# A change to a kernel

A Trainium2 kernel in raw Bass. Each change is traced through the code before it is run; then its result is given, and at the end why.

## The inputs

From the reference program:

~~~python
kernel_name = 'mk_gnn_preln_d4_gnn_r32_ae6f91'
~~~

The reference program's inputs, by name, type and shape:

~~~text
x: float32 [96, 1024]
src: int32 [1536]
dst: int32 [1536]
edge_type_5: int32 [1536]
edge_weight: float32 [1536]
L0_gnn_edge_type_weights: float32 [4]
L0_gnn_wq: float32 [1024, 1024]
L0_gnn_bq: float32 [1024]
L0_gnn_wk: float32 [1024, 1024]
L0_gnn_bk: float32 [1024]
L0_gnn_wv: float32 [1024, 1024]
L0_gnn_bv: float32 [1024]
L0_gnn_wiq: float32 [1024, 1024]
L0_gnn_biq: float32 [1024]
L0_gnn_wik: float32 [1024, 1024]
L0_gnn_bik: float32 [1024]
L0_gnn_wiv: float32 [1024, 1024]
L0_gnn_biv: float32 [1024]
L0_gnn_wo: float32 [1024, 1024]
L0_gnn_bo: float32 [1024]
L1_gnn_bias: float32 [1024]
L2_gnn_W: float32 [1024, 1024]
L2_gnn_b: float32 [1024]
L3_gnn_W1: float32 [1024, 256]
L3_gnn_b1: float32 [256]
L3_gnn_W2: float32 [256, 1024]
L3_gnn_b2: float32 [1024]
~~~

## The kernel

This version passes the check below. Parts that the changes do not touch are left out, as marked.

~~~python
from contextlib import ExitStack
import concourse.bass as bass
from concourse import mybir
N = 96
D = 1024
H = 16
DH = D // H
MID = 256
E = 1536
P = 128
KT = D // P
EC = E // P
HALF = 512
ETYPES = 4
EPS = 1e-5
SCALE = DH ** -0.5
NEG = 1.0e30
TPC = 2
CW = TPC * D
LAYERS = ["q", "k", "v", "iq", "ik", "iv", "o", "W"]
CPL = KT // TPC
C_W1 = len(LAYERS) * CPL
C_W2 = C_W1 + 1
NCHUNK = C_W2 + 1
WHOLE = {0, 1, 2, 23}
SPLIT = [c for c in range(NCHUNK) if c not in WHOLE]
RAW_RING = 6
SPLIT_RING = 5
WARM_UP = 12
KEEP_BUSY = (8, 8)
def gnn_kernel(nc, x, weights, bias_t, bias_rows, b1_row, edge_cols, edge_w, edge_rows, type_w, out):
    f32, f32r, bf16, i32 = (mybir.dt.float32, mybir.dt.float32r, mybir.dt.bfloat16, mybir.dt.int32)
    ALU = mybir.AluOpType
    ACT = mybir.ActivationFunctionType
    AX = mybir.AxisListType
    ctx = ExitStack()
    with ctx:
        def sb(name, shape, dt=f32):
            return ctx.enter_context(nc.sbuf_tensor(name, shape, dt))
        def sem(name):
            return ctx.enter_context(nc.semaphore(name))
# ... lines 42 to 44 left out
        set_a, set_b, set_c = ((sb(f"{n}_hi", [P, KT, N], f32r), sb(f"{n}_lo", [P, KT, N], f32r))
                               for n in ("set_a", "set_b", "set_c"))
        parts_of = {"h": set_a, "v": set_a, "ag": set_a, "q": set_b, "attn": set_b, "ah3": set_b,
                    "k": set_c, "ah2": set_c}
        h_t = sb("h_t", [P, KT, N])
        z_t = sb("z_t", [P, KT, N])
        xa = sb("xa", [N + 1, D])
        xb = sb("xb", [N, D])
        u = sb("u", [N, D])
        y_sb = sb("y_sb", [N, D])
        arena = sb("arena", [P, 4096])
        onehot = arena[:, :].bitcast(bf16)
        dst_oh = onehot[:, 0:2304].rearrange("p (c a n) -> p c a n", c=EC, a=2)
# ... lines 58 to 63 left out
        b_l2 = arena[0:N, 0:D]
        b2_tile = arena[0:N, 3072:4096]
# ... lines 66 to 80 left out
        tw = sb("tw", [P, ETYPES])
        spa = sb("spa", [P, ETYPES])
        spb = sb("spb", [P, ETYPES])
        sp = sb("sp", [P, ETYPES])
        code = sb("code", [P, EC])
        vtmp = sb("vtmp", [P, EC])
        vtmp2 = sb("vtmp2", [P, EC])
        iota_i = sb("iota_i", [P, N], i32)
        iota = sb("iota", [P, N])
        ident = sb("ident", [P, P])
        eye_one = sb("eye_one", [N + 1, N])
        ones = sb("ones", [P, N])
        eps_t = sb("eps_t", [P, 1])
        table = sb("table", [P, 1])
        stats = sb("stats", [N, 4, 4, 6])
        mv = sb("mv", [N, 4, 2])
        std = sb("std", [N, 4])
        rstd = sb("rstd", [N, 4])
        cnt = sb("cnt", [N, 2, N])
        deg = sb("deg", [N, 2])
# ... lines 101 to 103 left out
        a2t = sb("a2t", [N, N])
# ... lines 105 to 117 left out
        ps = ctx.enter_context(nc.psum_tensor("ps", [P, 8, HALF], f32))
        def place(h):
            return 4 * (2 * (h // 8) + h % 2) + h % 8 // 2
        def y_ps(i):
            return ps[0:N, 2 * i:2 * i + 2, :]
        PARTS = [(0, MID, MID + HALF), (1, MID + HALF, D), (2, 0, MID)]
        SL = [slice(a, b) for _, a, b in PARTS]
        def part_ps(i):
            bank, a, b = PARTS[i]
            return ps[0:N, bank, 0:b - a]
# ... lines 128 to 132 left out
        S = {}
        def ev(name):
            if name not in S:
                S[name] = sem(name)
            return S[name]
        y_slot = {"q": 0, "k": 1, "v": 0, "iq": 1, "ik": 0, "iv": 1}
        block = ctx.enter_context(nc.Block())
        def raw_slot(c):
            return c % RAW_RING
        def wait_raw(eng, c):
            eng.wait_ge(raw_in[raw_slot(c)], 16 * (c // RAW_RING + 1))
        def split_index(c):
            return SPLIT.index(c)
        def columns(tile):
            return slice(0, CW) if tile is None else slice(tile * D, (tile + 1) * D)
        tr_order = ["q", "k", "v", "iq", "ik"]
        bias_of = {"q": 0, "k": 1, "v": 2, "iq": 3, "ik": 4}
        NCONST = 5 + EC
        @block.sync
        def _(sp_):
            sp_.dma_start(xa[0:N, :], x).then_inc(ev("x_in"), 16)
            for c in range(NCHUNK):
                old = c - RAW_RING
                if old >= 0:
                    if old in WHOLE:
                        sp_.wait_ge(chunk_used, old + 1)
                    else:
                        sp_.wait_ge(lo_done, TPC * (split_index(old) + 1))
                sp_.dma_start(raw[:, raw_slot(c), :], weights[c]).then_inc(raw_in[raw_slot(c)], 16)
                if c == 5:
                    sp_.dma_start(xa[N:N + 1, :], bias_rows[0:1, :]).then_inc(ev("bo_in"), 16)
                if c == 27:
                    sp_.wait_ge(ev("tr_ik"), 2)
                    sp_.dma_start(y_sb[:], bias_rows[1:2, :].partition_broadcast(N)).then_inc(ev("l1b_in"), 16)
                if c == 29:
                    sp_.wait_ge(ev("probs_tr"), 4)
                    sp_.dma_start(b_l2, bias_rows[2:3, :].partition_broadcast(N)).then_inc(ev("l2b_in"), 16)
                if c == 31:
                    sp_.wait_ge(ev("attn_mm"), 4)
                    sp_.dma_start(b2_tile, bias_rows[3:4, :].partition_broadcast(N)).then_inc(ev("b2_in"), 16)
            sp_.wait_ge(ev("result"), 2)
            sp_.dma_start(out[:, MID:D], xa[0:N, MID:D]).then_inc(ev("stored0"), 16)
            sp_.wait_ge(ev("stored0"), 16)
        @block.gpsimd
        def _(pool):
            pool.iota(iota_i[:], pattern=[[1, N]], base=0, channel_multiplier=0).then_inc(consts, 1)
            pool.memset(ident[:], 0.0).then_inc(consts, 1)
            pool.memset(later[:], 1.0).then_inc(consts, 1)
            pool.memset(eye_one[:], 0.0).then_inc(ev("eye"), 1)
            pool.wait_ge(consts, 3)
            pool.affine_select(out=ident[:], in_=ident[:], compare_op=ALU.not_equal, fill=1.0, base=0,
                               pattern=[[-1, P]], channel_multiplier=1).then_inc(consts, 1)
            pool.affine_select(out=later[:], in_=later[:], compare_op=ALU.is_gt, fill=0.0, base=0,
                               pattern=[[1, P]], channel_multiplier=-1).then_inc(consts, 1)
            pool.wait_ge(ev("eye"), 1)
            pool.affine_select(out=eye_one[:], in_=eye_one[:], compare_op=ALU.not_equal, fill=1.0, base=0,
                               pattern=[[-1, N]], channel_multiplier=1).then_inc(ev("eye"), 1)
            pool.wait_ge(ev("eye"), 2)
            pool.affine_select(out=eye_one[:], in_=eye_one[:], compare_op=ALU.is_gt, fill=1.0, base=N,
                               pattern=[[0, N]], channel_multiplier=-1).then_inc(ev("eye"), 1)
            for c in range(EC):
                pool.memset(digit[:, c:c + 1], 16.0 ** c).then_inc(consts, 1)
            pool.wait_ge(ev("ecol_f"), 1)
            step = ev("code_step")
            steps = [0]
            def chained(ins):
                steps[0] += 1
                ins.then_inc(step, 1)
                pool.wait_ge(step, steps[0])
# ... lines 202 to 229 left out
            for j in range(ETYPES):
                k = (j + 1) % ETYPES
                chained(pool.tensor_scalar(mtmp[:], cls[:], float(j), sp[0:N, k:k + 1], ALU.is_equal, ALU.mult))
                last = pool.tensor_tensor(mask[:], mask[:], mtmp[:], ALU.add)
                if j < ETYPES - 1:
                    chained(last)
            last.then_inc(ev("mask"), 1)
            for b in range(4):
                pool.wait_ge(ev("row_sum"), b + 1)
                pool.tensor_tensor(probs[:, 4 * b:4 * b + 4, :], probs[:, 4 * b:4 * b + 4, :],
                                   rs[:, 4 * b:4 * b + 4].unsqueeze(2).broadcast_to((N, 4, N)),
                                   ALU.mult).then_inc(ev("normalized"), 1)
            pool.wait_ge(ev("l2b_in"), 16)
            pool.wait_ge(ev("a2_sum"), 1)
            pool.tensor_tensor(b_l2, b_l2, a2_sum[:].broadcast_to((N, D)), ALU.mult).then_inc(ev("l2b_rows"), 1)
            pool.wait_ge(ev("l1b_in"), 16)
            for i in range(2):
                pool.wait_ge(ev("x1_part"), i + 1)
                pool.tensor_tensor(xa[0:N, SL[i]], xa[0:N, SL[i]], y_sb[:, SL[i]], ALU.add).then_inc(ev("x2_part"), 1)
            pool.wait_ge(ev("l2b_rows"), 1)
            pool.wait_ge(ev("x2"), 1)
            pool.tensor_tensor(xb[:], xa[0:N, :], b_l2, ALU.add).then_inc(ev("x2_b"), 1)
            pool.wait_ge(ev("b2_in"), 16)
            pool.wait_ge(ev("x3"), 1)
            pool.tensor_tensor(xa[0:N, :], xb[:], b2_tile, ALU.add).then_inc(ev("x3_b"), 1)
        @block.scalar
        def _(act):
            act.wait_ge(ev("eps"), 1)
            act.activation(table[:], eps_t[:], ACT.Sqrt).then_inc(ev("tables"), 1)
            act.dma_start(ecol_i[:], edge_cols).then_inc(ev("ecol_in"), 16)
            act.dma_start(erow_i[:], edge_rows).then_inc(ev("row_in"), 16)
# ... lines 261 to 264 left out
            def split(c, tile=None):
                if c in WHOLE:
                    return
                i = split_index(c)
                wait_raw(act, c)
                if i >= SPLIT_RING:
                    act.wait_ge(chunk_used, SPLIT[i - SPLIT_RING] + 1)
                s = columns(tile)
                act.activation(w_hi[:, i % SPLIT_RING, s], raw[:, raw_slot(c), s], ACT.Copy)\
                   .then_inc(hi_done, TPC if tile is None else 1)
            def evacuate(name):
                act.wait_ge(chunk_used, CPL * (LAYERS.index(name) + 1))
                i = tr_order.index(name)
                if i:
                    act.wait_ge(ev(f"tr_{tr_order[i - 1]}"), 2)
                for hf in range(2):
                    act.activation(y_sb[:, hf * HALF:(hf + 1) * HALF], y_ps(y_slot[name])[:, hf, :],
                                   ACT.Copy).then_inc(ev(f"y_{name}"), 1)
            def leading(name, src, per):
                for b in range(KT // per):
                    act.wait_ge(ev(f"{name}_t"), b + 1)
                    s = slice(per * b, per * b + per)
                    act.activation(parts_of[name][0][:, s, :], src[:, s, :], ACT.Copy).then_inc(ev(f"{name}_h"), 1)
            def leading_ps(name, tiles, per):
                for b in range(tiles // per):
                    act.wait_ge(ev(f"{name}_mm"), b + 1)
                    act.activation(parts_of[name][0][:, per * b:per * (b + 1), :],
                                   ps[:, 4 + b, 0:per * N].rearrange("p (k n) -> p k n", k=per),
                                   ACT.Copy).then_inc(ev(f"{name}_h"), 1)
            def root(i):
                act.wait_ge(ev(f"mv{i}"), 1)
                act.activation(std[:, i:i + 1], mv[:, i, 1:2], ACT.Sqrt, bias=eps_t[0:N, :]).then_inc(ev(f"std{i}"), 1)
            root(0)
            act.wait_ge(ev("row_in"), 16)
            act.activation(erow, erow_i[:], ACT.Copy).then_inc(ev("erow"), 1)
            act.wait_ge(ev("tr_h"), 2)
            act.wait_ge(ev("h_t"), 1)
            act.activation(h_t[:, 4:8, :], ps[:, 3, 0:4 * N].rearrange("p (k n) -> p k n", k=4),
                           ACT.Copy).then_inc(ev("h_t"), 1)
            leading("h", h_t, 4)
            split(2)
            split(3)
            split(4)
            split(5)
            evacuate("q")
            split(6)
            split(7)
            leading("q", z_t, 4)
            split(8)
            split(9)
            act.wait_ge(ev("neg_abs"), 1)
            act.activation(spb[:], spa[:], ACT.Exp).then_inc(ev("sp_exp"), 1)
            evacuate("k")
            split(10)
            act.wait_ge(ev("sp_exp"), 1)
            act.activation(sp[:], spb[:], ACT.Ln, bias=1.0).then_inc(ev("sp_ln"), 1)
            split(11)
            leading("k", z_t, 4)
            for c in range(12, 14):
                split(c)
            evacuate("v")
            split(14)
            split(15)
            act.wait_ge(ev("deg"), 2)
            act.activation(dsq[:], deg[:], ACT.Sqrt).then_inc(ev("dsq"), 1)
            act.wait_ge(chunk_used, 3 * CPL)
            leading("v", z_t, 4)
            for c in range(16, 18):
                split(c)
            evacuate("iq")
            act.wait_ge(ev("tables"), 1)
            act.activation(table[:], eps_t[:], ACT.Exp).then_inc(ev("tables"), 1)
            for c in range(18, 21):
                split(c)
            split(21)
            split(22)
            evacuate("ik")
            split(24)
            for b in range(4):
                act.wait_ge(ev("row_max"), b + 1)
                for k in range(4):
                    h = 4 * b + k
                    last = act.activation(probs[:, h, :], probs[:, h, :], ACT.Exp, bias=nmx[:, h:h + 1], scale=-1.0,
                                          accum_out=sm[:, h:h + 1])
                last.then_inc(ev("exps"), 1)
            split(25)
            for b in range(4):
# ... lines 352 to 354 left out
                act.activation(probs_t[:, 4 * b:4 * b + 4, :], ps[0:N, 4 + b, 0:4 * N].rearrange("p (h m) -> p h m", h=4),
                               ACT.Copy).then_inc(ev("probs_t"), 1)
            leading("attn", z_t, 2)
            split(27)
            act.wait_ge(ev("tables"), 2)
            act.activation(table[:], eps_t[:], ACT.Sqrt).then_inc(ev("tables"), 1)
            split(28)
            split(29)
            for i in range(2):
                act.wait_ge(ev("stats1"), i + 1)
                act.activation(xa[0:N, SL[i]], part_ps(i), ACT.Copy).then_inc(ev("x1_part"), 1)
            root(1)
            root(2)
            leading_ps("ah2", KT, 2)
            for c in range(30, 34):
                split(c)
            root(3)
            leading_ps("ah3", KT, 2)
            act.wait_ge(ev("hid_mm"), 1)
            act.activation(hid, ps[0:N, 3, 0:MID], ACT.Relu).then_inc(ev("hid"), 1)
            leading_ps("ag", 2, 1)
            act.wait_ge(ev("result"), 3)
            act.dma_start(out[:, 0:MID], xa[0:N, 0:MID]).then_inc(ev("stored1"), 16)
            act.wait_ge(ev("stored1"), 16)
        @block.vector
        def _(dve):
            done = sem("dve_chain")
            chain = [0]
            def link(ins):
                chain[0] += 1
                ins.then_inc(done, 1)
                dve.wait_ge(done, chain[0])
            def split(c, tile=None):
                if c in WHOLE:
                    return
                i = split_index(c)
                dve.wait_ge(hi_done, TPC * i + (TPC if tile is None else tile + 1))
                s = columns(tile)
                dve.tensor_tensor(w_lo[:, i % SPLIT_RING, s], raw[:, raw_slot(c), s],
                                  w_hi[:, i % SPLIT_RING, s].bitcast(f32), ALU.subtract)\
                   .then_inc(lo_done, TPC if tile is None else 1)
            def add_bias(name, dst, banks):
                for b in range(2):
                    dve.wait_ge(ev(f"tr_{name}"), b + 1)
                    dve.tensor_tensor(dst[:, 4 * b:4 * b + 4, :],
                                      ps[:, banks[b], 0:4 * N].rearrange("p (k n) -> p k n", k=4),
                                      bt[:, bias_of[name], 4 * b:4 * b + 4].unsqueeze(2).broadcast_to((P, 4, N)),
                                      ALU.add).then_inc(ev(f"{name}_t"), 1)
            def rest(name, src, per, blocks):
                for b in blocks:
                    dve.wait_ge(ev(f"{name}_h"), b + 1)
                    s = slice(per * b, per * b + per)
                    hi, lo = parts_of[name]
                    dve.tensor_tensor(lo[:, s, :], src[:, s, :], hi[:, s, :].bitcast(f32),
                                      ALU.subtract).then_inc(ev(f"{name}_l"), 1)
            def rest_ps(name, tiles, per):
                for b in range(tiles // per):
                    s = slice(per * b, per * (b + 1))
                    hi, lo = parts_of[name]
                    dve.wait_ge(ev(f"{name}_h"), b + 1)
                    dve.tensor_tensor(lo[:, s, :], ps[:, 4 + b, 0:per * N].rearrange("p (k n) -> p k n", k=per),
                                      hi[:, s, :].bitcast(f32), ALU.subtract).then_inc(ev(f"{name}_l"), 1)
            def bn(i, seg, xt):
                return dve.bn_stats(stats[:, i, seg, :], xt)
            def aggregate(i, nseg):
                dve.bn_aggr(mv[:, i, :], stats[:, i, 0:nseg, :]).then_inc(ev(f"mv{i}"), 1)
            def reciprocal_std(i):
                dve.wait_ge(ev(f"std{i}"), 1)
                link(dve.reciprocal(rstd[:, i:i + 1], std[:, i:i + 1]))
            dve.memset(eps_t[:], EPS).then_inc(ev("eps"), 1)
            dve.memset(ones[:], 1.0).then_inc(ev("ones"), 1)
            link(dve.memset(coef[:], 1.0))
            dve.memset(coef[0:1, :], float(N)).then_inc(ev("coef"), 1)
            dve.wait_ge(ev("x_in"), 16)
            link(bn(0, 0, xa[0:N, 0:HALF]))
            link(bn(0, 1, xa[0:N, HALF:D]))
            aggregate(0, 2)
            dve.wait_ge(consts, 1)
            link(dve.tensor_copy(iota[:], iota_i[:]))
            dve.wait_ge(ev("mv0"), 1)
            for hf in range(2):
                s = slice(hf * HALF, (hf + 1) * HALF)
                if hf:
                    reciprocal_std(0)
                    dve.wait_ge(consts, 5)
                    dve.tensor_scalar(a_s[:], ident[0:N, 0:N], rstd[:, 0:1], None, ALU.mult).then_inc(ev("scale0"), 1)
                dve.tensor_scalar(u[:, s], xa[0:N, s], mv[:, 0, 0:1], 0.0, ALU.subtract, ALU.max).then_inc(ev("h0"), 1)
            dve.wait_ge(ev("ecol_in"), 16)
            dve.tensor_copy(ecol[:], ecol_i[:]).then_inc(ev("ecol_f"), 1)
            dve.wait_ge(ev("ecol_f"), 1)
            def one_hots(oh, k):
                dve.tensor_tensor(oh[:, :, 0, :], iota[:].unsqueeze(1).broadcast_to((P, EC, N)),
                                  ecol[:, k, :].unsqueeze(2).broadcast_to((P, EC, N)),
                                  ALU.is_equal).then_inc(ev("onehots"), 1)
            dve.wait_ge(ev("tr_h"), 1)
            dve.tensor_copy(h_t[:, 0:4, :], ps[:, 2, 0:4 * N].rearrange("p (k n) -> p k n", k=4)).then_inc(ev("h_t"), 1)
            one_hots(src_oh, 0)
# ... lines 452 to 454 left out
            link(dve.tensor_scalar(spa[:], tw[:], -1.0, None, ALU.mult))
            dve.tensor_tensor(spa[:], spa[:], tw[:], ALU.min).then_inc(ev("neg_abs"), 1)
            link(dve.tensor_scalar(vtmp2[:], ecol[:, 0, :], float(N), None, ALU.mult))
            link(dve.tensor_tensor(cell[:], vtmp2[:], ecol[:, 1, :], ALU.add))
# ... lines 459 to 469 left out
            dve.tensor_scalar(n_later[:], n_later[:], 0.0, None, ALU.is_equal).then_inc(ev("last"), 1)
# ... lines 471 to 479 left out
            dve.wait_ge(ev("graph_mm"), 2)
            dve.tensor_tensor(cnt[:, 0, :], ps[0:N, 5, 0:N], ident[0:N, 0:N], ALU.add).then_inc(ev("cnt0"), 1)
            link(dve.scalar_tensor_tensor(out=cls[:], in0=ident[0:N, 0:N], scalar=0.5, in1=ps[0:N, 5, N:2 * N],
                                          op0=ALU.mult, op1=ALU.max))
            dve.tensor_scalar(mask[:], cls[:], 0.0, None, ALU.is_gt).then_inc(ev("present"), 1)
            dve.tensor_scalar(cls_i[:], cls[:].bitcast(i32), 23, 3, ALU.logical_shift_right, ALU.bitwise_and)\
               .then_inc(ev("classes"), 1)
            dve.tensor_copy(w96t[:], ps[0:N, 6, 0:N]).then_inc(ev("w96t"), 1)
            dve.wait_ge(ev("cnt0"), 1)
            dve.tensor_reduce(deg[:, 0:1], cnt[:, 0, :], AX.X, ALU.add).then_inc(ev("deg"), 1)
            add_bias("k", z_t, (4, 7))
            split(11)
            rest("k", z_t, 4, range(2))
            split(12)
            split(13)
            dve.wait_ge(ev("cnt_tr"), 1)
            link(dve.tensor_copy(cnt[:, 1, :], ps[0:N, 5, 2 * N:3 * N]))
            dve.tensor_reduce(deg[:, 1:2], cnt[:, 1, :], AX.X, ALU.add).then_inc(ev("deg"), 1)
            split(14)
            add_bias("v", z_t, (4, 7))
            split(15)
            rest("v", z_t, 4, range(2))
            dve.wait_ge(ev("dsq"), 1)
            link(dve.reciprocal(dinv[:], dsq[:]))
            for i in range(2):
                dve.tensor_scalar(half_a[:, i, :], cnt[:, i, :], dinv[:, i:i + 1], None,
                                  ALU.mult).then_inc(ev("half_a"), 1)
            dve.wait_ge(ev("sp_ln"), 1)
            link(dve.tensor_scalar(spa[:], tw[:], 0.0, None, ALU.max))
            dve.tensor_tensor(sp[:], sp[:], spa[:], ALU.add).then_inc(ev("softplus"), 1)
            for c in range(16, 19):
                split(c)
            add_bias("iq", q2t, (4, 5))
            split(19)
            dve.wait_ge(ev("half_tr"), 2)
            dve.tensor_scalar(a2t[:], ps[0:N, 7, 0:N], dinv[:, 0:1], None, ALU.mult).then_inc(ev("adjacency"), 1)
            dve.tensor_scalar(a3t[:], ps[0:N, 7, N:2 * N], dinv[:, 1:2], None, ALU.mult).then_inc(ev("adjacency"), 1)
            split(20)
# ... lines 518 to 535 left out
            dve.wait_ge(ev("iv_half"), 1)
            dve.tensor_copy(v2[:, 0:HALF], y_ps(y_slot["iv"])[:, 0, :]).then_inc(ev("v2a"), 1)
            split(25)
            dve.wait_ge(ev("iv_half"), 2)
            dve.tensor_copy(v2[:, HALF:D], y_ps(y_slot["iv"])[:, 1, :]).then_inc(ev("v2b"), 1)
            for b in range(4):
                s = slice(2 * b, 2 * b + 2)
                dve.wait_ge(ev("attn_mm"), b + 1)
                dve.tensor_tensor(z_t[:, s, :], ps[:, 4 + b, 0:2 * N].rearrange("p (k n) -> p k n", k=2),
                                  bt[:, 5, s].unsqueeze(2).broadcast_to((P, 2, N)), ALU.add).then_inc(ev("attn_t"), 1)
                if b:
                    rest("attn", z_t, 2, [b - 1])
            rest("attn", z_t, 2, [3])
            split(26)
            split(27)
            dve.wait_ge(ev("row_mm"), 1)
            dve.tensor_copy(a2_sum[:], ps[0:N, 3, 0:1]).then_inc(ev("a2_sum"), 1)
            split(28)
            split(29, 0)
            for i in range(3):
                dve.wait_ge(ev("o_part"), i + 1)
                bn(1, i, part_ps(i)).then_inc(ev("stats1"), 1)
            dve.wait_ge(ev("stats1"), 3)
            aggregate(1, 3)
            dve.wait_ge(ev("mv1"), 1)
            dve.tensor_scalar(u[:, 0:N], part_ps(2)[:, 0:N], mv[:, 1, 0:1], 0.0, ALU.subtract, ALU.max).then_inc(ev("u1"), 1)
            dve.wait_ge(ev("l1b_in"), 16)
            link(dve.tensor_tensor(xa[0:N, SL[2]], part_ps(2), y_sb[:, SL[2]], ALU.add))
            dve.wait_ge(ev("tr_u1"), 1)
            dve.tensor_copy(u1t[:], ps[0:N, 4, 0:N]).then_inc(ev("u1t"), 1)
            for i in range(2):
                dve.wait_ge(ev("x2_part"), i + 1)
                bn(2, i, xa[0:N, SL[i]])
            reciprocal_std(1)
            dve.wait_ge(ev("l1_mm"), 1)
            dve.scalar_tensor_tensor(out=xa[0:N, 0:N], in0=ps[0:N, 5, 0:N], scalar=rstd[:, 1:2], in1=xa[0:N, 0:N],
                                     op0=ALU.mult, op1=ALU.add).then_inc(ev("x2"), 1)
            dve.wait_ge(ev("x2"), 1)
            link(bn(2, 2, xa[0:N, SL[2]]))
            def norm_and_scale(i, xt, at, key):
                aggregate(i, 3)
                dve.wait_ge(ev(f"mv{i}"), 1)
                for hf in range(2):
                    s = slice(hf * HALF, (hf + 1) * HALF)
                    if hf:
                        reciprocal_std(i)
                        dve.tensor_scalar(a_s[:], at[:], rstd[:, i:i + 1], None, ALU.mult).then_inc(ev(f"as_{key}"), 1)
                    dve.tensor_scalar(u[:, s], xt[:, s], mv[:, i, 0:1], 0.0, ALU.subtract, ALU.max)\
                       .then_inc(ev(f"u_{key}"), 1)
            norm_and_scale(2, xa[0:N, :], a2t, "ah2")
            rest_ps("ah2", KT, 2)
            split(29, 1)
            for c in range(30, 34):
                split(c)
            dve.wait_ge(ev("x2_b"), 1)
            for i in range(3):
                dve.wait_ge(ev("W_part"), i + 1)
                x3 = dve.tensor_tensor(xb[:, SL[i]], part_ps(i), xb[:, SL[i]], ALU.add)
                if i == 2:
                    x3.then_inc(ev("x3"), 1)
                    dve.wait_ge(ev("x3"), 1)
                else:
                    link(x3)
                link(bn(3, i, xb[:, SL[i]]))
            norm_and_scale(3, xb, a3t, "ah3")
            rest_ps("ah3", KT, 2)
            rest_ps("ag", 2, 1)
            dve.wait_ge(ev("x3_b"), 1)
            for i in range(3):
                dve.wait_ge(ev("W2_part"), i + 1)
                dve.tensor_tensor(xa[0:N, SL[i]], part_ps(i), xa[0:N, SL[i]], ALU.add).then_inc(ev("result"), 1)
        @block.tensor
        def _(pe):
            def mm(o, l, r, start, stop):
                return pe.matmul(o, l, r, start=start, stop=stop)
            whole_of = {"h": h_t, "v": z_t, "attn": z_t}
            def wait_split(c, tile):
                if c not in WHOLE:
                    pe.wait_ge(lo_done, TPC * split_index(c) + tile + 1)
            def operands(c, z):
                if c in WHOLE:
                    wait_raw(pe, c)
                    return [(whole_of[z], raw[:, raw_slot(c), :].rearrange("p (t n) -> p t n", t=TPC))]
                i = split_index(c)
                hi = w_hi[:, i % SPLIT_RING, :].rearrange("p (t n) -> p t n", t=TPC)
                lo = w_lo[:, i % SPLIT_RING, :].rearrange("p (t n) -> p t n", t=TPC)
                zh, zl = parts_of[z]
                return [(zh, hi), (zh, lo), (zl, hi)]
            def chunk(name, c, z, tiles=range(TPC)):
                pairs = operands(c, z)
                for t in tiles:
                    wait_split(c, t)
                    kt = TPC * (c % CPL) + t
                    for pi, (zp, w) in enumerate(pairs):
                        for hf in range(2):
                            last = mm(y_ps(y_slot[name])[:, hf, :], zp[:, kt, :], w[:, t, hf * HALF:(hf + 1) * HALF],
                                      kt == 0 and pi == 0, kt == KT - 1 and pi == len(pairs) - 1)
                if TPC - 1 in tiles:
                    last.then_inc(chunk_used, 1)
            def last_chunks(chunks, kt0, z, outs, part_done, first=False, between=None):
                pairs = [operands(c, z) for c in chunks]
                for oi, (acc, a, b) in enumerate(outs):
                    for ci, c in enumerate(chunks):
                        for t in range(TPC):
                            if oi == 0:
                                wait_split(c, t)
                            kt = kt0 + TPC * ci + t
                            for pi, (zp, w) in enumerate(pairs[ci]):
                                stop = c == chunks[-1] and t == TPC - 1 and pi == len(pairs[ci]) - 1
                                last = mm(acc, zp[:, kt, :], w[:, t, a:b], first and ci == 0 and t == 0 and pi == 0, stop)
                        if oi == len(outs) - 1 and c != chunks[-1]:
                            last.then_inc(chunk_used, 1)
                    last.then_inc(part_done, 1)
                    if oi == 0 and between:
                        between()
                pe.wait_ge(part_done, len(outs))
                pe.nop().then_inc(chunk_used, 1)
            def transposes(name, banks):
                for b in range(2):
                    pe.wait_ge(ev(f"y_{name}"), b + 1)
                    for k in range(4):
                        kt = 4 * b + k
                        last = pe.transpose(ps[:, banks[b], k * N:(k + 1) * N], y_sb[:, kt * P:(kt + 1) * P],
                                            ident[0:N, 0:N])
                    last.then_inc(ev(f"tr_{name}"), 1)
            def keep_busy(n):
                for _ in range(n):
                    mm(ps[:, 6, 0:P], ident[:], ident[:], True, True)
# ... lines 664 to 666 left out
            for b in range(2):
                pe.wait_ge(ev("h0"), b + 1)
                for k in range(4):
                    kt = 4 * b + k
                    last = mm(ps[:, 2 + b, k * N:(k + 1) * N], u[:, kt * P:(kt + 1) * P], a_s[:], True, True)
                last.then_inc(ev("tr_h"), 1)
            pe.wait_ge(ev("h_t"), 1)
            chunk("q", 0, "h", (0,))
# ... lines 675 to 743 left out
            def transpose_probs(banks):
                for b in banks:
                    pe.wait_ge(ev("normalized"), b + 1)
                    for k in range(4):
                        last = pe.transpose(ps[0:N, 4 + b, k * N:(k + 1) * N], probs[:, 4 * b + k, :], ident[0:N, 0:N])
                    last.then_inc(ev("probs_tr"), 1)
            last_chunks([22, 23], 4, "v", [(y_ps(1)[:, hf, :], hf * HALF, (hf + 1) * HALF) for hf in range(2)],
                        ev("iv_half"), between=lambda: transpose_probs(range(2)))
            transpose_probs(range(2, 4))
            for b in range(4):
                pe.wait_ge(ev("v2b" if b >= 2 else "v2a"), 1)
                pe.wait_ge(ev("probs_t"), 2 * (b // 2) + 2)
                for k in range(4):
                    h = 4 * b + k
                    r = slice(DH * (h % 2), DH * (h % 2) + DH)
                    c0 = (k // 2) * N
                    last = mm(ps[r, 4 + b, c0:c0 + N], v2[:, h * DH:(h + 1) * DH], probs_t[:, place(h), :], True, True)
                last.then_inc(ev("attn_mm"), 1)
            def residual_layer(c0, z, blocks, part_done, first=True):
                for ci in range(CPL - 2):
                    pe.wait_ge(blocks, ci + 1)
                    pairs = operands(c0 + ci, z)
                    for t in range(TPC):
                        wait_split(c0 + ci, t)
                        kt = TPC * ci + t
                        for pi, (zp, w) in enumerate(pairs):
                            for i, (_, a, b) in enumerate(PARTS):
                                last = mm(part_ps(i), zp[:, kt, :], w[:, t, a:b], first and kt == 0 and pi == 0, False)
                    last.then_inc(chunk_used, 1)
                pe.wait_ge(blocks, CPL)
                last_chunks([c0 + 2, c0 + 3], 4, z, [(part_ps(i), a, b) for i, (_, a, b) in enumerate(PARTS)], part_done)
            pe.wait_ge(ev("ones"), 1)
            mm(ps[0:N, 3, 0:1], a2t[:], ones[0:N, 0:1], True, True).then_inc(ev("row_mm"), 1)
            pe.wait_ge(ev("eye"), 3)
            pe.wait_ge(ev("bo_in"), 16)
            for i in range(3):
                mm(part_ps(i), eye_one[:], xa[:, SL[i]], True, False)
            residual_layer(6 * CPL, "attn", ev("attn_l"), ev("o_part"), first=False)
            pe.wait_ge(ev("u1"), 1)
            pe.transpose(ps[0:N, 4, 0:N], u[:, 0:N], ident[0:N, 0:N]).then_inc(ev("tr_u1"), 1)
            pe.wait_ge(ev("u1t"), 1)
            mm(ps[0:N, 5, 0:N], u1t[:], w96t[:], True, True).then_inc(ev("l1_mm"), 1)
            keep_busy(KEEP_BUSY[0])
            def aggregation(key):
                pe.wait_ge(ev(f"as_{key}"), 1)
                for b in range(4):
                    pe.wait_ge(ev(f"u_{key}"), b // 2 + 1)
                    for k in range(2):
                        kt = 2 * b + k
                        last = mm(ps[:, 4 + b, k * N:(k + 1) * N], u[:, kt * P:(kt + 1) * P], a_s[:], True, True)
                    last.then_inc(ev(f"{key}_mm"), 1)
            aggregation("ah2")
            residual_layer(7 * CPL, "ah2", ev("ah2_l"), ev("W_part"))
            pe.wait_ge(ev("b1_in"), 16)
            mm(ps[0:N, 3, 0:MID], ones[0:1, :], b1[:], True, False)
            keep_busy(KEEP_BUSY[1])
            aggregation("ah3")
            i = split_index(C_W1)
            hi_z, lo_z = parts_of["ah3"]
            for kt in range(KT):
                if kt % 4 == 0:
                    wait_split(C_W1, kt // 4)
                if kt % 2 == 0:
                    pe.wait_ge(ev("ah3_l"), kt // 2 + 1)
                s = slice(kt * MID, (kt + 1) * MID)
                hi, lo = w_hi[:, i % SPLIT_RING, s], w_lo[:, i % SPLIT_RING, s]
                mm(ps[0:N, 3, 0:MID], hi_z[:, kt, :], hi, False, False)
                mm(ps[0:N, 3, 0:MID], hi_z[:, kt, :], lo, False, False)
                last = mm(ps[0:N, 3, 0:MID], lo_z[:, kt, :], hi, False, kt == KT - 1)
            last.then_inc(ev("hid_mm"), 1)
            pe.wait_ge(ev("hid"), 1)
            for k in range(2):
                mm(ps[:, 4 + k, 0:N], hid[:, k * P:(k + 1) * P], a3t[:], True, True).then_inc(ev("ag_mm"), 1)
            pe.wait_ge(ev("ag_l"), 2)
            last_chunks([C_W2], 0, "ag", [(part_ps(i), a, b) for i, (_, a, b) in enumerate(PARTS)], ev("W2_part"), first=True)
def kernel(**inputs):
# ... lines 820 to 823 left out
    def chunks(w_kn):
        k, n = w_kn.shape
        return w_kn.reshape(k // (TPC * P), TPC, P, n).transpose(0, 2, 1, 3).reshape(-1, P, TPC * n)
# ... lines 827 to 831 left out
    bias_rows = np.stack([a[n] for n in ("L0_gnn_bo", "L1_gnn_bias", "L2_gnn_b", "L3_gnn_b2")])
# ... lines 833 to 840 left out
    aps = [nc.dram_tensor(n, v.shape, mybir.dt.from_np(v.dtype), kind="ExternalInput").ap() for n, v in arrays.items()]
    out = nc.dram_tensor("out", (N, D), mybir.dt.float32, kind="ExternalOutput").ap()
# ... lines 843 to 846 left out
~~~

## The check

Each version is built for the chip and then run in the instruction-level simulator with its race detector on. The run must end, and the outputs must be finite and agree with the reference within bounds. A version can fail by a data race, a semaphore race, a deadlock, NaN or inf, wrong values, a read of memory that it has not written, or a refusal by the build. The simulator fills memory that was never written with NaN and refuses most reads of bytes that still belong to an earlier tile.

## Change 1, to the kernel above

~~~diff
--- before.py
+++ after.py
@@ -27,7 +27,7 @@
 RAW_RING = 6
 SPLIT_RING = 5
 WARM_UP = 12
-KEEP_BUSY = (8, 8)
+KEEP_BUSY = (4, 10, 16)
 def gnn_kernel(nc, x, weights, bias_t, bias_rows, b1_row, edge_cols, edge_w, edge_rows, type_w, out):
     f32, f32r, bf16, i32 = (mybir.dt.float32, mybir.dt.float32r, mybir.dt.bfloat16, mybir.dt.int32)
     ALU = mybir.AluOpType
@@ -48,7 +48,7 @@
                     "k": set_c, "ah2": set_c}
         h_t = sb("h_t", [P, KT, N])
         z_t = sb("z_t", [P, KT, N])
-        xa = sb("xa", [N + 1, D])
+        xa = sb("xa", [N, D])
         xb = sb("xb", [N, D])
         u = sb("u", [N, D])
         y_sb = sb("y_sb", [N, D])
@@ -88,7 +88,6 @@
         iota_i = sb("iota_i", [P, N], i32)
         iota = sb("iota", [P, N])
         ident = sb("ident", [P, P])
-        eye_one = sb("eye_one", [N + 1, N])
         ones = sb("ones", [P, N])
         eps_t = sb("eps_t", [P, 1])
         table = sb("table", [P, 1])
@@ -150,7 +149,7 @@
         NCONST = 5 + EC
         @block.sync
         def _(sp_):
-            sp_.dma_start(xa[0:N, :], x).then_inc(ev("x_in"), 16)
+            sp_.dma_start(xa[:], x).then_inc(ev("x_in"), 16)
             for c in range(NCHUNK):
                 old = c - RAW_RING
                 if old >= 0:
@@ -159,8 +158,9 @@
                     else:
                         sp_.wait_ge(lo_done, TPC * (split_index(old) + 1))
                 sp_.dma_start(raw[:, raw_slot(c), :], weights[c]).then_inc(raw_in[raw_slot(c)], 16)
-                if c == 5:
-                    sp_.dma_start(xa[N:N + 1, :], bias_rows[0:1, :]).then_inc(ev("bo_in"), 16)
+                if c == 23:
+                    sp_.wait_ge(ev("tr_h"), 2)
+                    sp_.dma_start(u[:], bias_rows[0:1, :].partition_broadcast(N)).then_inc(ev("bo_in"), 16)
                 if c == 27:
                     sp_.wait_ge(ev("tr_ik"), 2)
                     sp_.dma_start(y_sb[:], bias_rows[1:2, :].partition_broadcast(N)).then_inc(ev("l1b_in"), 16)
@@ -171,25 +171,18 @@
                     sp_.wait_ge(ev("attn_mm"), 4)
                     sp_.dma_start(b2_tile, bias_rows[3:4, :].partition_broadcast(N)).then_inc(ev("b2_in"), 16)
             sp_.wait_ge(ev("result"), 2)
-            sp_.dma_start(out[:, MID:D], xa[0:N, MID:D]).then_inc(ev("stored0"), 16)
+            sp_.dma_start(out[:, MID:D], xa[:, MID:D]).then_inc(ev("stored0"), 16)
             sp_.wait_ge(ev("stored0"), 16)
         @block.gpsimd
         def _(pool):
             pool.iota(iota_i[:], pattern=[[1, N]], base=0, channel_multiplier=0).then_inc(consts, 1)
             pool.memset(ident[:], 0.0).then_inc(consts, 1)
             pool.memset(later[:], 1.0).then_inc(consts, 1)
-            pool.memset(eye_one[:], 0.0).then_inc(ev("eye"), 1)
             pool.wait_ge(consts, 3)
             pool.affine_select(out=ident[:], in_=ident[:], compare_op=ALU.not_equal, fill=1.0, base=0,
                                pattern=[[-1, P]], channel_multiplier=1).then_inc(consts, 1)
             pool.affine_select(out=later[:], in_=later[:], compare_op=ALU.is_gt, fill=0.0, base=0,
                                pattern=[[1, P]], channel_multiplier=-1).then_inc(consts, 1)
-            pool.wait_ge(ev("eye"), 1)
-            pool.affine_select(out=eye_one[:], in_=eye_one[:], compare_op=ALU.not_equal, fill=1.0, base=0,
-                               pattern=[[-1, N]], channel_multiplier=1).then_inc(ev("eye"), 1)
-            pool.wait_ge(ev("eye"), 2)
-            pool.affine_select(out=eye_one[:], in_=eye_one[:], compare_op=ALU.is_gt, fill=1.0, base=N,
-                               pattern=[[0, N]], channel_multiplier=-1).then_inc(ev("eye"), 1)
             for c in range(EC):
                 pool.memset(digit[:, c:c + 1], 16.0 ** c).then_inc(consts, 1)
             pool.wait_ge(ev("ecol_f"), 1)
@@ -239,19 +232,21 @@
                 pool.tensor_tensor(probs[:, 4 * b:4 * b + 4, :], probs[:, 4 * b:4 * b + 4, :],
                                    rs[:, 4 * b:4 * b + 4].unsqueeze(2).broadcast_to((N, 4, N)),
                                    ALU.mult).then_inc(ev("normalized"), 1)
+            pool.wait_ge(ev("bo_in"), 16)
+            pool.tensor_tensor(xa[:], xa[:], u[:], ALU.add).then_inc(ev("x_bo"), 1)
             pool.wait_ge(ev("l2b_in"), 16)
             pool.wait_ge(ev("a2_sum"), 1)
             pool.tensor_tensor(b_l2, b_l2, a2_sum[:].broadcast_to((N, D)), ALU.mult).then_inc(ev("l2b_rows"), 1)
             pool.wait_ge(ev("l1b_in"), 16)
             for i in range(2):
-                pool.wait_ge(ev("x1_part"), i + 1)
-                pool.tensor_tensor(xa[0:N, SL[i]], xa[0:N, SL[i]], y_sb[:, SL[i]], ALU.add).then_inc(ev("x2_part"), 1)
+                pool.wait_ge(ev("stats1"), i + 1)
+                pool.tensor_tensor(xa[:, SL[i]], xa[:, SL[i]], y_sb[:, SL[i]], ALU.add).then_inc(ev("x2_part"), 1)
             pool.wait_ge(ev("l2b_rows"), 1)
             pool.wait_ge(ev("x2"), 1)
-            pool.tensor_tensor(xb[:], xa[0:N, :], b_l2, ALU.add).then_inc(ev("x2_b"), 1)
+            pool.tensor_tensor(xb[:], xa[:], b_l2, ALU.add).then_inc(ev("x2_b"), 1)
             pool.wait_ge(ev("b2_in"), 16)
             pool.wait_ge(ev("x3"), 1)
-            pool.tensor_tensor(xa[0:N, :], xb[:], b2_tile, ALU.add).then_inc(ev("x3_b"), 1)
+            pool.tensor_tensor(xa[:], xb[:], b2_tile, ALU.add).then_inc(ev("x3_b"), 1)
         @block.scalar
         def _(act):
             act.wait_ge(ev("eps"), 1)
@@ -302,6 +297,10 @@
             act.activation(h_t[:, 4:8, :], ps[:, 3, 0:4 * N].rearrange("p (k n) -> p k n", k=4),
                            ACT.Copy).then_inc(ev("h_t"), 1)
             leading("h", h_t, 4)
+            act.wait_ge(ev("neg_abs"), 1)
+            act.activation(spb[:], spa[:], ACT.Exp).then_inc(ev("sp_exp"), 1)
+            act.wait_ge(ev("sp_exp"), 1)
+            act.activation(sp[:], spb[:], ACT.Ln, bias=1.0).then_inc(ev("sp_ln"), 1)
             split(2)
             split(3)
             split(4)
@@ -312,12 +311,8 @@
             leading("q", z_t, 4)
             split(8)
             split(9)
-            act.wait_ge(ev("neg_abs"), 1)
-            act.activation(spb[:], spa[:], ACT.Exp).then_inc(ev("sp_exp"), 1)
             evacuate("k")
             split(10)
-            act.wait_ge(ev("sp_exp"), 1)
-            act.activation(sp[:], spb[:], ACT.Ln, bias=1.0).then_inc(ev("sp_ln"), 1)
             split(11)
             leading("k", z_t, 4)
             for c in range(12, 14):
@@ -332,11 +327,11 @@
             for c in range(16, 18):
                 split(c)
             evacuate("iq")
-            act.wait_ge(ev("tables"), 1)
-            act.activation(table[:], eps_t[:], ACT.Exp).then_inc(ev("tables"), 1)
             for c in range(18, 21):
                 split(c)
             split(21)
+            act.wait_ge(ev("tables"), 1)
+            act.activation(table[:], eps_t[:], ACT.Exp).then_inc(ev("tables"), 1)
             split(22)
             evacuate("ik")
             split(24)
@@ -360,9 +355,6 @@
             act.activation(table[:], eps_t[:], ACT.Sqrt).then_inc(ev("tables"), 1)
             split(28)
             split(29)
-            for i in range(2):
-                act.wait_ge(ev("stats1"), i + 1)
-                act.activation(xa[0:N, SL[i]], part_ps(i), ACT.Copy).then_inc(ev("x1_part"), 1)
             root(1)
             root(2)
             leading_ps("ah2", KT, 2)
@@ -374,7 +366,7 @@
             act.activation(hid, ps[0:N, 3, 0:MID], ACT.Relu).then_inc(ev("hid"), 1)
             leading_ps("ag", 2, 1)
             act.wait_ge(ev("result"), 3)
-            act.dma_start(out[:, 0:MID], xa[0:N, 0:MID]).then_inc(ev("stored1"), 16)
+            act.dma_start(out[:, 0:MID], xa[:, 0:MID]).then_inc(ev("stored1"), 16)
             act.wait_ge(ev("stored1"), 16)
         @block.vector
         def _(dve):
@@ -426,8 +418,8 @@
             link(dve.memset(coef[:], 1.0))
             dve.memset(coef[0:1, :], float(N)).then_inc(ev("coef"), 1)
             dve.wait_ge(ev("x_in"), 16)
-            link(bn(0, 0, xa[0:N, 0:HALF]))
-            link(bn(0, 1, xa[0:N, HALF:D]))
+            link(bn(0, 0, xa[:, 0:HALF]))
+            link(bn(0, 1, xa[:, HALF:D]))
             aggregate(0, 2)
             dve.wait_ge(consts, 1)
             link(dve.tensor_copy(iota[:], iota_i[:]))
@@ -438,7 +430,7 @@
                     reciprocal_std(0)
                     dve.wait_ge(consts, 5)
                     dve.tensor_scalar(a_s[:], ident[0:N, 0:N], rstd[:, 0:1], None, ALU.mult).then_inc(ev("scale0"), 1)
-                dve.tensor_scalar(u[:, s], xa[0:N, s], mv[:, 0, 0:1], 0.0, ALU.subtract, ALU.max).then_inc(ev("h0"), 1)
+                dve.tensor_scalar(u[:, s], xa[:, s], mv[:, 0, 0:1], 0.0, ALU.subtract, ALU.max).then_inc(ev("h0"), 1)
             dve.wait_ge(ev("ecol_in"), 16)
             dve.tensor_copy(ecol[:], ecol_i[:]).then_inc(ev("ecol_f"), 1)
             dve.wait_ge(ev("ecol_f"), 1)
@@ -492,10 +484,10 @@
             rest("k", z_t, 4, range(2))
             split(12)
             split(13)
+            split(14)
             dve.wait_ge(ev("cnt_tr"), 1)
             link(dve.tensor_copy(cnt[:, 1, :], ps[0:N, 5, 2 * N:3 * N]))
             dve.tensor_reduce(deg[:, 1:2], cnt[:, 1, :], AX.X, ALU.add).then_inc(ev("deg"), 1)
-            split(14)
             add_bias("v", z_t, (4, 7))
             split(15)
             rest("v", z_t, 4, range(2))
@@ -552,26 +544,28 @@
             dve.tensor_copy(a2_sum[:], ps[0:N, 3, 0:1]).then_inc(ev("a2_sum"), 1)
             split(28)
             split(29, 0)
+            dve.wait_ge(ev("x_bo"), 1)
             for i in range(3):
                 dve.wait_ge(ev("o_part"), i + 1)
-                bn(1, i, part_ps(i)).then_inc(ev("stats1"), 1)
+                link(dve.tensor_tensor(xa[:, SL[i]], part_ps(i), xa[:, SL[i]], ALU.add))
+                bn(1, i, xa[:, SL[i]]).then_inc(ev("stats1"), 1)
             dve.wait_ge(ev("stats1"), 3)
             aggregate(1, 3)
             dve.wait_ge(ev("mv1"), 1)
-            dve.tensor_scalar(u[:, 0:N], part_ps(2)[:, 0:N], mv[:, 1, 0:1], 0.0, ALU.subtract, ALU.max).then_inc(ev("u1"), 1)
+            dve.tensor_scalar(u[:, 0:N], xa[:, 0:N], mv[:, 1, 0:1], 0.0, ALU.subtract, ALU.max).then_inc(ev("u1"), 1)
             dve.wait_ge(ev("l1b_in"), 16)
-            link(dve.tensor_tensor(xa[0:N, SL[2]], part_ps(2), y_sb[:, SL[2]], ALU.add))
+            link(dve.tensor_tensor(xa[:, SL[2]], xa[:, SL[2]], y_sb[:, SL[2]], ALU.add))
             dve.wait_ge(ev("tr_u1"), 1)
             dve.tensor_copy(u1t[:], ps[0:N, 4, 0:N]).then_inc(ev("u1t"), 1)
             for i in range(2):
                 dve.wait_ge(ev("x2_part"), i + 1)
-                bn(2, i, xa[0:N, SL[i]])
+                bn(2, i, xa[:, SL[i]])
             reciprocal_std(1)
             dve.wait_ge(ev("l1_mm"), 1)
-            dve.scalar_tensor_tensor(out=xa[0:N, 0:N], in0=ps[0:N, 5, 0:N], scalar=rstd[:, 1:2], in1=xa[0:N, 0:N],
+            dve.scalar_tensor_tensor(out=xa[:, 0:N], in0=ps[0:N, 5, 0:N], scalar=rstd[:, 1:2], in1=xa[:, 0:N],
                                      op0=ALU.mult, op1=ALU.add).then_inc(ev("x2"), 1)
             dve.wait_ge(ev("x2"), 1)
-            link(bn(2, 2, xa[0:N, SL[2]]))
+            link(bn(2, 2, xa[:, SL[2]]))
             def norm_and_scale(i, xt, at, key):
                 aggregate(i, 3)
                 dve.wait_ge(ev(f"mv{i}"), 1)
@@ -582,7 +576,7 @@
                         dve.tensor_scalar(a_s[:], at[:], rstd[:, i:i + 1], None, ALU.mult).then_inc(ev(f"as_{key}"), 1)
                     dve.tensor_scalar(u[:, s], xt[:, s], mv[:, i, 0:1], 0.0, ALU.subtract, ALU.max)\
                        .then_inc(ev(f"u_{key}"), 1)
-            norm_and_scale(2, xa[0:N, :], a2t, "ah2")
+            norm_and_scale(2, xa[:], a2t, "ah2")
             rest_ps("ah2", KT, 2)
             split(29, 1)
             for c in range(30, 34):
@@ -603,7 +597,7 @@
             dve.wait_ge(ev("x3_b"), 1)
             for i in range(3):
                 dve.wait_ge(ev("W2_part"), i + 1)
-                dve.tensor_tensor(xa[0:N, SL[i]], part_ps(i), xa[0:N, SL[i]], ALU.add).then_inc(ev("result"), 1)
+                dve.tensor_tensor(xa[:, SL[i]], part_ps(i), xa[:, SL[i]], ALU.add).then_inc(ev("result"), 1)
         @block.tensor
         def _(pe):
             def mm(o, l, r, start, stop):
@@ -759,7 +753,7 @@
                     c0 = (k // 2) * N
                     last = mm(ps[r, 4 + b, c0:c0 + N], v2[:, h * DH:(h + 1) * DH], probs_t[:, place(h), :], True, True)
                 last.then_inc(ev("attn_mm"), 1)
-            def residual_layer(c0, z, blocks, part_done, first=True):
+            def residual_layer(c0, z, blocks, part_done):
                 for ci in range(CPL - 2):
                     pe.wait_ge(blocks, ci + 1)
                     pairs = operands(c0 + ci, z)
@@ -768,22 +762,19 @@
                         kt = TPC * ci + t
                         for pi, (zp, w) in enumerate(pairs):
                             for i, (_, a, b) in enumerate(PARTS):
-                                last = mm(part_ps(i), zp[:, kt, :], w[:, t, a:b], first and kt == 0 and pi == 0, False)
+                                last = mm(part_ps(i), zp[:, kt, :], w[:, t, a:b], kt == 0 and pi == 0, False)
                     last.then_inc(chunk_used, 1)
                 pe.wait_ge(blocks, CPL)
                 last_chunks([c0 + 2, c0 + 3], 4, z, [(part_ps(i), a, b) for i, (_, a, b) in enumerate(PARTS)], part_done)
             pe.wait_ge(ev("ones"), 1)
             mm(ps[0:N, 3, 0:1], a2t[:], ones[0:N, 0:1], True, True).then_inc(ev("row_mm"), 1)
-            pe.wait_ge(ev("eye"), 3)
-            pe.wait_ge(ev("bo_in"), 16)
-            for i in range(3):
-                mm(part_ps(i), eye_one[:], xa[:, SL[i]], True, False)
-            residual_layer(6 * CPL, "attn", ev("attn_l"), ev("o_part"), first=False)
+            residual_layer(6 * CPL, "attn", ev("attn_l"), ev("o_part"))
+            keep_busy(KEEP_BUSY[0])
             pe.wait_ge(ev("u1"), 1)
             pe.transpose(ps[0:N, 4, 0:N], u[:, 0:N], ident[0:N, 0:N]).then_inc(ev("tr_u1"), 1)
             pe.wait_ge(ev("u1t"), 1)
             mm(ps[0:N, 5, 0:N], u1t[:], w96t[:], True, True).then_inc(ev("l1_mm"), 1)
-            keep_busy(KEEP_BUSY[0])
+            keep_busy(KEEP_BUSY[1])
             def aggregation(key):
                 pe.wait_ge(ev(f"as_{key}"), 1)
                 for b in range(4):
@@ -796,7 +787,7 @@
             residual_layer(7 * CPL, "ah2", ev("ah2_l"), ev("W_part"))
             pe.wait_ge(ev("b1_in"), 16)
             mm(ps[0:N, 3, 0:MID], ones[0:1, :], b1[:], True, False)
-            keep_busy(KEEP_BUSY[1])
+            keep_busy(KEEP_BUSY[2])
             aggregation("ah3")
             i = split_index(C_W1)
             hi_z, lo_z = parts_of["ah3"]
~~~

### Trace

1. The hunks in order.
 - `KEEP_BUSY` becomes `(4, 10, 16)`.
 - `xa` shrinks from 97 to 96 rows, and `eye_one` goes.
 - Sync loads all of `xa`. The `bo` row is no longer loaded at c == 5. At c == 23 it goes into `u`, broadcast, after `tr_h` ≥ 2.
 - Gpsimd loses the three `eye` steps. It gains `xa += u` with `x_bo`, and its `x1_part` waits become `stats1` waits.
 - Scalar does the softplus Exp and Ln before `split(2)`. The Exp table warm-up moves after `split(21)`, and the two copies into `xa` go.
 - Vector moves `split(14)` ahead of the `cnt_tr` wait. It now adds `part_ps(i)` into `xa`, takes statistics from `xa`, and centres from `xa`.
 - Tensor loses the three `eye_one` matmuls and two waits. `residual_layer` loses `first`, and a third `keep_busy` is added.

2. Shape of `xa`. Every printed use takes all 96 rows. `SL` is 256:768, 768:1024 and 0:256, all inside 1024. No printed line still names row N, `eye_one` or `ev("x1_part")`, and `eye` has neither increment nor wait left. `consts` never counted the `eye` steps, so `wait_ge(consts, 3)` and the later count of 5 keep their meaning.

3. Does the DMA into `u` overwrite bytes still being read? Vector writes the halves of `u` with `h0` 1 and 2. Tensor waits for `h0` b+1, runs four matmuls that read `u`, and increments `tr_h` on the last. `tr_h` = 2 therefore means all eight are complete, since the Trainium skill (TensorE page) states that matmuls complete in program order. Sync waits for that before the DMA. The next printed write of `u` is `u1`, on Vector.

4. Can Sync block there? At c == 23, old = 17. `split_index(17)` is 14, since 0, 1 and 2 are removed, so it waits for `lo_done` ≥ 30, an unchanged wait. `tr_h` is far in the past by then. The source `bias_rows[0:1, :].partition_broadcast(N)` is [96, 1024] f32, the same as `u`.

5. Pool's `xa[:] += u[:]`. It waits for `bo_in` 16, the full DMA count. Earlier readers of `xa` are `bn(0, 0)` and `bn(0, 1)`, both linked, and the two `h0` subtractions. Those are before `h0` = 2, then `tr_h` = 2, then the DMA, then `bo_in`. The `x_in` load lies before them all. So the chain orders every old read against this write. Both operands and the output are SBUF f32 on partitions 0 to 95, legal for Pool. Each core works on its own partitions, so no cross-core read arises.

6. Vector's new reads of `xa`. `dve.wait_ge(ev("x_bo"), 1)` stands before the loop, so the pool write has landed, and the pool's read of `u` has ended before `u1` writes `u[:, 0:N]`.
 - Trip i = 0: `o_part` ≥ 1; `xa[:, 256:768] = part_ps(0) + xa`, one PSUM input and one SBUF input; `link` waits for it; `bn` reads 512 values and sets `stats1` to 1.
 - Trip i = 1: 256 columns from bank 1.
 - Trip i = 2: 256 columns from bank 2 into 0:256.
 The read-after-write inside a trip is closed by `link`, which the Trainium skill (VectorE page) requires because the drain alone does not cover it.

7. Does Pool's layer-1 bias add meet Vector's work? Pool waits for `stats1` ≥ i+1, raised by the `bn` that is the last reader of slice i. At i = 0 Pool rewrites 256:768 while Vector works on 768:1024 or 0:256, which are disjoint. At i = 1 the same holds. `bn(2, i)` waits for `x2_part` i+1. Pool is the only waiter that needs 1 or 2, and Vector is the only incrementer, so no other increment can stand in.

8. Slice 2. `dve.wait_ge(ev("stats1"), 3)` precedes `aggregate(1, 3)` and also completes the last `bn`. The centring reads `xa[:, 0:N]`, linked before. The next add writes `xa[:, SL[2]]` over the bytes that centring reads, with no wait on `u1`. Is that write-after-read open? Both are Vector instructions on a strict FIFO. The Trainium skill says the next op does not start until the pipe empties at the end of the earlier one, by when its input is consumed. The stale hazard it warns of is read-after-write only. Closed.

9. Values. The old PSUM sum was x + bo + attention·Wo. The new `xa` holds (x + bo) plus the same product, and statistics and centring both read it. Then `y_sb` and `l1_mm` are added as before. `part_ps(2)[:, 0:N]` covered columns 0:96, which is exactly `xa[:, 0:N]`. The arithmetic agrees.

10. Accumulation start. Without the seed, `kt == 0 and pi == 0` gives start=True on banks 0, 1 and 2, one group per bank. At kt = 1 it is False. `last_chunks` has first=False and kt0 = 4, so it only accumulates. The same expression serves the W layer, where `first` used to default to True. Banks 2 and 3 were read for `v2a` and `v2b`, both waited on before the attention matmuls. The removed waits on `eye` and `bo_in` ordered none of these reads.

11. Later reuse of banks 0 to 2. Vector now reads them last, in the three adds. The W layer waits for `ah2_l` ≥ 1, issued after those linked adds. Scalar no longer reads them, so no wait is missing there.

12. The new `keep_busy(4)` writes bank 6, columns 0:128, after the output layer. The last reader of bank 6 is the `attn_t` add for b = 2. `residual_layer` waits for `attn_l` ≥ 4, and `attn_l` 3 already requires `attn_h` 3, hence `attn_t` 3. No engine reads bank 6 during the filler. The 16 fillers follow the W layer, which waited for `ah2_l` 4, after all reads of bank 6. `aggregation("ah3")` writes it next on the same engine with start=True. The index `KEEP_BUSY[2]` exists.

13. Softplus moved ahead of `split(3)` on Scalar. Is there a cycle? Vector reaches `neg_abs` after `tr_h` 1, the `h_t` copy, one `one_hots`, three lines left out and a linked op. Scalar has already issued `leading("h", ...)`, so a wait on `h_h` there would be served. A `split(3)` inside the omitted three lines would close a cycle, but they cannot be read, and the printed lines show none. `sp` is next touched after `sp_ln` 1, and `spa` is rewritten only after that wait too. Exp to Ln keeps its `sp_exp` wait.

14. `split(14)` before `cnt_tr` on Vector. It needs `hi_done` of chunk 14. Scalar reaches it after `evacuate("v")`: `chunk_used` ≥ 12 and `tr_k` 2. Chunk 11 needs Vector's `split(11)`, which is earlier. Scalar's ring wait is `chunk_used` ≥ 10 (index 11, `SPLIT[6]` = 9). Scalar's `deg` wait comes after `split(15)`, so it does not hold this back. Tensor's lines around `cnt_tr` are left out; none printed needs `deg` before chunk 11.

15. The warm-up move keeps `tables` at 1, then 2, then 3, each waited on by the next write of `table`. Pool's new wait on `bo_in` needs only Sync's c == 23. Vector's wait on `x_bo` needs `row_sum` work, which is already required for `attn_mm` earlier on Vector. No cycle appears.

16. Weighing. The riskiest new access is Pool's in-place add on `xa` with `u` as staging, closed by `tr_h` ≥ 2, then `bo_in`, then `dve.wait_ge(ev("x_bo"), 1)`. The residual doubt is a deadlock through omitted lines around `neg_abs` or `cnt_tr`, or an unseen use of `u`. The printed lines give no fault, so the forecast is a pass.

Verdict before the run: it passes the check (chance of passing: 87 in 100).

### Result

The version failed with a data race.

~~~text
RaceCondition: Single-core race (core 0)
WRITE(xa) without proper synchronization with prior op READ(xa) which is DVE instruction #123, but this WRITE is only synchronized with DVE instructions through #122.
Prior Instruction I-682 : DVE TensorScalarPtr wait:S[mv1]>=1 out=[dt.float32@u_set:[[1024, 96], [1, 96]]] in=[dt.float32@xa_set:[[1024, 96], [1, 96]], dt.float32@mv_set+2:[[8, 96], [1, 1]], 0] op0=AluOpType.subtract reverse0=False op1=AluOpType.max reverse1=False apply_transpose=False is_tensor_scalar_addr=False is_scalar_tensor_tensor=False is_tensor_tensor_scan=False negate_second_output=False  update:S[u1]++1
Current Instruction I-684 : DVE TensorTensor wait:S[l1b_in]>=16 out=[dt.float32@xa_set:[[1024, 96], [1, 256]]] in=[dt.float32@xa_set:[[1024, 96], [1, 256]], dt.float32@y_sb_set:[[1024, 96], [1, 256]]] op=AluOpType.add  update:S[dve_chain]++1
~~~

## Trying a fix

The message names two Vector instructions. I-682 is the centring that reads `xa[:, 0:N]`, 96 columns from column 0, and raises `u1`; it is the read counted as #123. I-684 is the linked add that writes `xa[:, SL[2]]`, columns 0 to 255, and is synchronized only through #122. Between them stands only `dve.wait_ge(ev("l1b_in"), 16)`, a DMA count that says nothing of the centring. Issue order is not completion, so the bytes may be rewritten while they are read. The change set it off by centring from `xa[:, 0:N]` instead of `part_ps(2)[:, 0:N]`. A repair must make the add wait for the centring. `u1` already marks its end, so a Vector wait on `u1` suffices and `xa` stays the source. The other printed rewrites of `xa` wait on `stats1` or on links.

~~~diff
--- before.py
+++ after.py
@@ -555,4 +555,5 @@
             dve.tensor_scalar(u[:, 0:N], xa[:, 0:N], mv[:, 1, 0:1], 0.0, ALU.subtract, ALU.max).then_inc(ev("u1"), 1)
             dve.wait_ge(ev("l1b_in"), 16)
+            dve.wait_ge(ev("u1"), 1)
             link(dve.tensor_tensor(xa[:, SL[2]], xa[:, SL[2]], y_sb[:, SL[2]], ALU.add))
             dve.wait_ge(ev("tr_u1"), 1)
~~~

The only increment of `u1` is the completion of the centring, so the wait orders its read of columns 0 to 95 before the linked add. It cannot block, because the centring is issued earlier on Vector and needs only `mv1`, and no count changes. Tensor still sees `u1` reach 1. What remains is a later race hidden by this one, perhaps in left-out lines; the printed accesses to `xa`, `u` and the banks appear ordered, so a pass is likely. Chance of passing: 91 in 100.

The patched version passed the check.

The run confirms that the missing order was this one and the check found no second fault behind it; the patched version was not run on a chip. The patch cures the fault and keeps the whole change, giving up only the overlap of the centring with the add. "The other printed rewrites of `xa` wait on `stats1` or on links" is false: Pool's add of `u` waits for `bo_in`, and its last write for `x3`.

## Why change 1 failed

The rule comes from the message: a write over bytes that an earlier Vector instruction reads needs that instruction's completion; queue order does not count. Before the change the pair shared no bytes of `xa`.

Chip harm is unclear. The Trainium skill (VectorE page) measures stale data in a same-engine read-after-write, and this pair is a write-after-read; the page says an instruction not held starts earlier, and with every operand starting at partition 0 its model does not hold the add.

The trace in hindsight. Step 8 met the exact pair and closed it wrongly. It relied on a strict FIFO and on "the next op does not start until the pipe empties".

That was assumed to be ordering. The same page says that a next op which is not held starts earlier. Its held rule, applied to operands that all start at partition 0, would have shown that the drain gives no such guarantee.

The printed code also gave a hint: other dependent Vector pairs go through `link` or a wait that covers the first of the pair, and this one had only a wait on `l1b_in`.

Step 9 noted that `xa[:, 0:N]` replaces `part_ps(2)[:, 0:N]` but checked only values, not the new overlap with the following write. The slot index, semaphore and bank counts in steps 4, 12 and 14 recount correctly.

To carry over. When a change makes a Vector instruction read a buffer that a later Vector instruction rewrites, check for a wait between them that covers the reader's completion, on its own semaphore or through a chain, or for an explicit drain. Neither queue order nor a wait on an unrelated DMA supplies it under this checker.
